# A change to a kernel

A Trainium2 kernel in raw Bass. Each change is traced through the code before it is run; then its result is given, and at the end why.

## The inputs

From the reference program:

~~~python
kernel_name = 'mk_flamingo_gated_d2_seqx_r8_be4e16'
~~~

The reference program's inputs, by name, type and shape:

~~~text
x: float32 [4, 512, 128]
ctx_1024: float32 [4, 77, 128]
mask_SxS2_ik0: int32 [512, 77]
g_xattn: float32 [2]
g_ffn: float32 [2]
L0_xattn_Wq: float32 [128, 128]
L0_xattn_Wkv: float32 [128, 256]
L0_xattn_Wo: float32 [128, 128]
L0_xattn_bo: float32 [128]
L0_ffn_Wr: float32 [128, 8]
L0_ffn_br: float32 [8]
L0_ffn_W1: float32 [8, 128, 256]
L0_ffn_b1: float32 [8, 256]
L0_ffn_W2: float32 [8, 256, 128]
L0_ffn_b2: float32 [8, 128]
L1_xattn_Wq: float32 [128, 128]
L1_xattn_bq: float32 [128]
L1_xattn_Wk: float32 [128, 128]
L1_xattn_bk: float32 [128]
L1_xattn_Wv: float32 [128, 128]
L1_xattn_bv: float32 [128]
L1_xattn_Wo: float32 [128, 128]
L1_xattn_bo: float32 [128]
L1_ffn_w_gate: float32 [8, 128]
L1_ffn_w_gate_proj: float32 [8, 256, 128]
L1_ffn_w_up_proj: float32 [8, 256, 128]
L1_ffn_w_down_proj: float32 [8, 128, 256]
~~~

## The kernel

This version passes the check below. Parts that the changes do not touch are left out, as marked.

~~~python
from contextlib import ExitStack
import concourse.bass as bass
from concourse import mybir
F32 = mybir.dt.float32
F32R = mybir.dt.float32r
BF16 = mybir.dt.bfloat16
I32 = mybir.dt.int32
ALU = mybir.AluOpType
ACT = mybir.ActivationFunctionType
AX = mybir.AxisListType
P = 128
D = 128
LAYERS = 2
NB, SEQ, KEYS = 4, 512, 77
TPB = SEQ // P
NT = NB * TPB
TOKENS = NB * SEQ
HEADS, HD = 16, 8
GROUPS, HPG = 4, 4
GK = HPG * KEYS
KT = 3
KROWS = 103
KSIZE = [min(KROWS, GK - KROWS * j) for j in range(KT)]
NS = KT * GROUPS
SCALE = float(HD) ** -0.5
EPS = 1e-5
E, HID = 8, 256
# ... lines 28 to 30 left out
SLOTS = 8
ROWS = 14
SHORT = 4
LAG_UP, LAG_DOWN, LAG_OUT = 1, 3, 4
CHOICES = [1, 2]
PARTS = 4
PART_NB = 2
PART_TOKENS = PART_NB * SEQ
TILES = [(PART_TOKENS * CHOICES[p // 2] + E * (P - 1)) // P for p in range(PARTS)]
FIRST = [sum(TILES[:p]) for p in range(PARTS)]
REGION = PART_TOKENS + P
# ... lines 42 to 48 stand in the diff
NOROW = 1 << 20
C_ID, C_COS, C_SIN = 0, P, P + SEQ
C_HM = C_SIN + SEQ
C_HMV = C_HM + HPG
C_U = C_HMV + KT * 32
C_DESC = C_U + P
C_EB = C_DESC + E
C_K128 = C_EB + E
C_LT = C_K128 + EXPERT_BLOCKS
C_J = C_LT + E * E
C_END = C_J + max(TILES)
# ... lines 60 to 63 left out
W_BQ = W_BR + E
W_BK = W_BQ + 1
W_END = W_BK + 1
SCORE_BANKS, RING = 2, 3
AUG_KEY = 32
AT = {
    "gather": 0, "results": 0, "stats": -26, "normalise": -25, "bias": 9, "maxima": -12, "turn": -22, "project": -20, "high": -19, "low": -19,
    "split": -3, "augment": -2, "weigh0": 5, "weigh1": 9, "weigh2": 13, "sums": 13, "den": 15, "widen": 15, "rden": 17,
# ... lines 72 to 77 stand in the diff
}
LAST = NS * (NB - 1)
SECOND = 95
RETURNED_FRONT = [
# ... lines 82 to 88 stand in the diff
UNITS_ALONE = [2] * 8
FRONT = {"stats", "normalise", "turn", "project", "high", "low"}
SECOND_FRONT = 6
TILE_AT = [51, 70, SECOND + 51, SECOND + 77]
WEIGHTS_AHEAD, ROWS_AHEAD = 5, 7
RETURN_AT = TILE_AT[2] + TILES[2] + LAG_OUT + 4
END = TILE_AT[3] + TILES[3] + LAG_OUT
STEPS = range(AT["stats"], END + 2 * NB + 1)
KEYS_AT = [-21, LAST + 12]
KEYS_SPREAD_AT = [-18, LAST + 14]
VALUES_AT = [[-2, -1, 0], [LAST + 26, LAST + 28, LAST + 30]]
BLOCKS_BY_ACT_AT = [-17, LAST + 25]
BLOCKS_BY_DVE_AT = [-17, LAST + 27]
SET_UP_AT = -14
MASK_AT = -5
def at_step(n, stage):
    l, b = divmod(n, NB)
    if l and stage in RETURNED_FRONT[b]:
# ... lines 107 to 112 stand in the diff
def score_tiles(k):
    return [(NB * l + (k - SECOND * l) // NS, (k - SECOND * l) % NS) for l in range(LAYERS) if 0 <= k - SECOND * l < NB * NS]
def max_units(k):
    found = []
    for n in range(LAYERS * NB):
        units = UNITS_ALONE if n == NB else UNITS
        i = k - at_step(n, "maxima")
        if 0 <= i < len(units):
            found += [(n, sum(units[:i]) + u) for u in range(units[i])]
    return found
def part_of(n):
    return n // PART_NB
def plans(k):
    return [p for p in range(PARTS) if at_step(PART_NB * p + PART_NB - 1, "plan") == k]
def tile_steps(k):
    return [(p, k - TILE_AT[p]) for p in range(PARTS) if 0 <= k - TILE_AT[p] <= TILES[p] - 1 + LAG_OUT]
def layer_of(j):
    return int(j >= FIRST[2])
def bcast(ap, axis, n):
    ap = ap.unsqueeze(axis)
    shape = list(ap.shape)
    shape[axis] = n
    return ap.broadcast_to(shape)
def two_layers(nc, x_in, ctx_in, ctxk_in, mask_in, gates_in, w0_in, w1_in, f0_in, f1_in, const_in, aug_in, ids_in, pad_in, out):
    w_in, f_in = [w0_in, w1_in], [f0_in, f1_in]
    with ExitStack() as ctx:
        def sb(name, shape, dt=F32):
            return ctx.enter_context(nc.sbuf_tensor(name, shape, dt))
        def pb(name):
# ... lines 142 to 148 stand in the diff
        ident = cst[:, C_ID:C_ID + P]
        cos, sin = cst[:, C_COS:C_COS + SEQ], cst[:, C_SIN:C_SIN + SEQ]
        hm = cst[:, C_HM:C_HM + HPG]
        hmv = cst[:, C_HMV:C_HMV + KT * 32].rearrange("p (j c) -> p j c", j=KT)
        desc, ebase = cst[:, C_DESC:C_DESC + E], cst[:, C_EB:C_EB + E]
        probs = sb("probs", [P, NS, SEQ])
        fw = sb("fw", [P, SLOTS, max(FW)])
        spare = probs[:, :, :].rearrange("p s c -> p (s c)")
# ... lines 157 to 159 left out
        pad = sb("pad", [P, PAY])
# ... lines 161 to 197 left out
        mv2 = sb("mv2", [P, TPB, 2])
        ve2 = sb("ve2", [P, TPB])
        rstd2 = sb("rstd2", [P, TPB])
        pay = [sb(f"pay{c}", [P, 2 * TPB, PAY]) for c in range(2)]
        nT2 = sb("nT2", [P, SEQ])
        lg = sb("lg", [P, TPB, E])
        lg2 = sb("lg2", [P, TPB, E])
        wt = sb("wt", [P, TPB, E])
        wm = sb("wm", [P, TPB])
# ... lines 207 to 212 stand in the diff
        expd = sb("expd", [P, TPB, E])
        se = sb("se", [P, TPB])
        re = sb("re", [P, TPB])
        rk = sb("rk", [P, TPB, E])
        ginv = sb("ginv", [P, TPB])
        slotf = sb("slotf", [P, TPB])
        slot = [sb(f"slot{c}", [P, NT], I32) for c in range(2)]
        gt = sb("gt", [P, E, EXPERT_BLOCKS])
        tiles = sb("tiles", [P, E])
        cumx = sb("cumx", [P, E, E])
        cum = sb("cum", [P, E])
        le = sb("le", [P, max(TILES), E])
        let = sb("let", [P, max(TILES), E])
        ej = sb("ej", [P, max(TILES)])
        kj = sb("kj", [P, max(TILES)])
        bj = sb("bj", [P, max(TILES)])
        meta = [sb(f"meta{p}", [1, 2, TILES[p]], I32) for p in range(PARTS)]
        pad_row = sb("pad_row", [1, E])
        pad_at = [sb(f"pad_at{p}", [1, E], I32) for p in range(PARTS)]
        xt = sb("xt", [P, ROWS, PAY])
# ... lines 233 to 243 left out
        zeros = xt[:, 0, 0:D]
        up_bank = ps_s
        turn_bank = [ps_n, ps_d]
        vtmp = [yin[0], [probs[:, NS // 2 + j, :] for j in range(KT)]]
# ... lines 248 to 256 left out
        padded, filled, s_zero = [None, None, sem("padded2"), sem("padded3")], [sem(f"filled{p}") for p in range(PARTS // 2)], sem("s_zero")
# ... lines 258 to 272 left out
        var2, rstd2_ok, nrm2_ok, pay_tr, nT2_ok = sem("var2"), sem("rstd2_ok"), sem("nrm2_ok"), sem("pay_tr"), sem("nT2_ok")
        pay2_ok = sem("pay2_ok")
        sh_ok, ex_ok, ohs_ok, slot_ok, scattered = sem("sh_ok"), sem("ex_ok"), sem("ohs_ok"), sem("slot_ok"), [sem(f"scattered{n}") for n in range(LAYERS * NB)]
        meta_ok = sem("meta_ok")
        s_dve, s_act, s_pool = sem("s_dve"), sem("s_act"), sem("s_pool")
        w_ld, r_ld = [sem(f"w_ld{i}") for i in range(SLOTS)], [sem(f"r_ld{i}") for i in range(ROWS)]
        f_bank, f_xT, f_up, f_hid = sem("f_bank"), sem("f_xT"), sem("f_up"), sem("f_hid")
        f_th, f_silu, f_y = sem("f_th"), sem("f_silu"), sem("f_y")
        f_put = [sem(f"f_put{i}") for i in range(ROWS)]
        y_ld = [[[sem(f"y_ld{l}_{b}_{c}") for c in range(CHOICES[l])] for b in range(NB)] for l in range(LAYERS)]
        x_ok, o_put = sem("x_ok"), sem("o_put")
# ... lines 284 to 289 stand in the diff
            def __init__(self, n=0):
                self.n = n
            def next(self):
                self.n += 1
                return self.n - 1
        def turn_step(p, t):
            return sum(TILES[q] + LAG_DOWN for q in range(p)) + t
# ... lines 297 to 303 left out
        def last_tiles(p):
            return range(FIRST[p] + TILES[p] - ROWS, FIRST[p] + TILES[p])
        def weights_of(j):
            return fw[:, j % SLOTS, :]
        def rows_of(j):
            return xt[:, j % ROWS, :]
        def return_at(b):
            return RETURN_AT + 3 * b if b < PART_NB else END + b
        @block.sync
        def _(sp):
# ... lines 314 to 327 left out
            def spread_q(n):
                if n >= 3:
                    sp.wait_ge(sc_full, NS * (n - 2))
# ... lines 331 to 337 left out
            def dummy_rows():
                sp.wait_ge(ld_pad, 16)
                for p in range(PARTS // 2, PARTS):
                    sp.dma_start(routed[p][DUMMY * P:(DUMMY + 1) * P, :], pad[:, :]).then_inc(padded[p], 16)
            def pad_rows(p):
                sp.wait_ge(pad_ok, p - PARTS // 2 + 1)
                _, offsets = nc.values_load_multi_w_load_instructions(
                    pad_at[p][0:1, :], engines=(mybir.EngineType.SP,), min_val=0, max_val=(DUMMY - 1) * P * PAY,
                    skip_runtime_bounds_check_because="no expert has more rows than a part has tokens")
                for e in range(E):
                    at = offsets[e]
                    sp.dma_start(routed[p].rearrange("k c -> (k c)")[bass.ds(at, P * PAY)].rearrange("(p c) -> p c", p=P), pad[:, :]).then_inc(padded[p], 16)
            weights_at, rows_from = [{}, {}, {}, {}], [{}, {}, {}, {}]
            def offsets(p, row, t, count, last):
                _, values = nc.values_load_multi_w_load_instructions(
                    meta[p][0:1, row, t:t + count], engines=(mybir.EngineType.SP,), min_val=0, max_val=last,
                    skip_runtime_bounds_check_because="plan clamps it")
                return {t + i: v for i, v in enumerate(values)}
            def load_weights(p, t):
                l, j = p // 2, FIRST[p] + t
                if t == 0:
                    sp.wait_ge(meta_ok, p + 1)
                    if p == 0:
                        for q in range(PARTS // 2):
                            sp.wait_ge(filled[q], 16)
                if t % SLOTS == 0:
                    weights_at[p].update(offsets(p, 0, t, min(SLOTS, TILES[p] - t), (E - 1) * P * FW[l]))
                if j >= SLOTS:
                    sp.wait_ge(f_y, j - SLOTS + 1)
# ... lines 367 to 374 stand in the diff
                    if p // 2:
                        sp.wait_ge(padded[p], 16 * (E + 1))
                if j >= ROWS:
# ... lines 378 to 384 stand in the diff
                sp.wait_ge(f_y, j + 1)
                sp.dma_start(tile_rows(p, t), rows_of(j)[:, 0:D]).then_inc(r_ld[j % ROWS], 16)
            def load_results(b):
                p = part_of(NB + b)
                if b % PART_NB == 0:
                    for j in last_tiles(p):
                        sp.wait_ge(*returned(j))
                    sp.wait_ge(pv_ok, KT * NB * LAYERS)
                for c in range(CHOICES[1]):
                    src = expert_out[c * TOKENS + b * SEQ:c * TOKENS + (b + 1) * SEQ, :].rearrange("(t p) d -> p t d", p=P)
                    if not c:
                        sp.wait_ge(x_ok, b + 1)
                    sp.dma_start(yin[c][b].rearrange("p (t c) -> p t c", c=D), src).then_inc(y_ld[1][b][c], 16)
# ... lines 398 to 400 left out
            for k in STEPS:
# ... lines 402 to 407 left out
                    if k == return_at(b) + 5:
                        store(b)
                for p in range(PARTS):
                    planned = at_step(PART_NB * p + PART_NB - 1, "plan")
                    if p < 2 and LAG_OUT <= k - TILE_AT[p] < TILES[p] + LAG_OUT:
                        keep_tile(p, k - TILE_AT[p] - LAG_OUT)
                    for t in range(TILES[p]):
# ... lines 415 to 421 stand in the diff
                    if n == 1:
                        sp.dma_start(w[1][:, :], w_in[1]).then_inc(ld_w[1], 16)
                        dummy_rows()
            sp.wait_ge(o_put, 16 * NB)
        @block.gpsimd
        def _(pool):
            chain = Count()
            def link(ins):
                ins.then_inc(s_pool, 1)
                pool.wait_ge(s_pool, chain.next() + 1)
# ... lines 432 to 436 left out
            for p in range(PARTS):
                last = nc.gpsimd.memset(run[p][:, 0, :], 0.0)
            last.then_inc(s_const, 1)
            def power(var, ve_, rstd_, done, n):
                pool.wait_ge(var, n + 1)
                link(nc.gpsimd.tensor_scalar(ve_[:, :], (mv if var is var1 else mv2)[:, :, 1], EPS, None, ALU.add))
                nc.gpsimd.tensor_tensor(rstd_[:, :], ve_[:, :], half[:, :], ALU.pow).then_inc(done, 1)
            def add_q(n):
# ... lines 445 to 447 left out
                nc.gpsimd.tensor_tensor(qr1[:, :], qr1[:, :], qr2[:, :], ALU.add).then_inc(q_ok, 1)
            def add_bias(n):
                l, b = divmod(n, NB)
                pool.wait_ge(s_tgbo, l + 1)
                pool.wait_ge(nrm_ok, n + 1)
                xb = x[:, b * TPB:(b + 1) * TPB, :]
                nc.gpsimd.tensor_tensor(xb, xb, bcast(tgbo[l][:, :], 1, TPB), ALU.add).then_inc(xb_ok, 1)
            def scatter(n, i):
                l, b = divmod(n, NB)
                if i == 0:
                    pool.wait_ge(slot_ok, n + 1)
                    if l == 0:
                        pool.wait_ge(filled[part_of(n)], 16)
                    if l:
                        pool.wait_ge(pay2_ok, n - NB + 1)
                for c in range(CHOICES[l]):
# ... lines 464 to 475 stand in the diff
            def put_tile(p, t):
                j = FIRST[p] + t
                pool.wait_ge(f_y, j + 1)
                pool.indirect_dma_start(
                    out=expert_out, out_offset=bass.IndirectOffsetOnAxis(ap=rows_of(j)[:, D:D + 1].bitcast(I32), axis=0),
                    in_=rows_of(j)[:, 0:D], in_offset=None, bounds_check=last_row, oob_is_err=False).then_inc(f_put[j % ROWS], 16)
            def gather(b):
                p = part_of(b)
                if b % PART_NB == 0:
# ... lines 485 to 488 left out
                for i in range(TPB):
                    t = b * TPB + i
                    pool.indirect_dma_start(
                        out=yin[0][b][:, i * D:(i + 1) * D], out_offset=None,
                        in_=routed[p], in_offset=bass.IndirectOffsetOnAxis(ap=slot[0][:, t:t + 1], axis=0)).then_inc(y_ld[0][b][0], 16)
            for k in STEPS:
                for n in due("project", k):
                    if n < NB:
                        add_q(n)
                for n in due("stats", k):
                    power(var1, ve, rstd, rstd1_ok, n)
                    if n == 0:
                        nc.gpsimd.memset(zeros, 0.0).then_inc(s_zero, 1)
                for n in due("bias", k):
                    add_bias(n)
                for n in due("stats2", k):
                    power(var2, ve2, rstd2, rstd2_ok, n)
# ... lines 506 to 508 left out
                for i in range(TPB):
                    for n in due(f"scatter{i}", k):
                        scatter(n, i)
                for n in due("gather", k):
                    if n >= NB:
                        gather(n - NB)
# ... lines 515 to 518 left out
        def _(act):
# ... lines 520 to 524 left out
            for c in range(2):
                nc.scalar.activation(select[:, c, :, 2 * c:2 * c + 2, :], bcast(ident.rearrange("p (g r) -> p g r", g=GROUPS), 2, 2), ACT.Copy).then_inc(s_select, 1)
# ... lines 527 to 535 left out
            def copy_augT(n):
                act.wait_ge(augt_tr, n + 1)
                if n >= 2:
                    act.wait_ge(sc_full, NS * (n - 1))
                nc.scalar.activation(augT[n % 2][:, :], ps_t[:, :], ACT.Copy).then_inc(augT_ok, 1)
            def exps(n, s):
                j, g = score_tile(s)
                act.wait_ge(sc_full, NS * n + s + 1)
                if n and g == 0:
                    act.wait_ge(pv_ok, KT * (n - 1) + j + 1)
                nc.scalar.activation(probs[0:KSIZE[j], s, :], ps_s[(NS * n + s) % SCORE_BANKS][0:KSIZE[j], :], ACT.Exp, scale=SCALE).then_inc(exp_ok, 1)
# ... lines 547 to 552 left out
            def widen_rd(n):
# ... lines 554 to 556 left out
                nc.scalar.activation(rdx[:, :].rearrange("p (q d) -> p q d", d=HD),
                                     bcast(rd[:, :, :].rearrange("p t h -> p (t h)"), 2, HD), ACT.Copy).then_inc(rdx_ok, 1)
            def copy_nT2(n):
                act.wait_ge(pay_tr, n + 1)
                nc.scalar.activation(nT2[:, :], ps_t[:, :], ACT.Copy).then_inc(nT2_ok, 1)
            def route_exp(n):
# ... lines 563 to 565 left out
                else:
                    nc.scalar.activation(se[:, :], shifted[:, :, 0], ACT.Exp).then_inc(ex_ok, 1)
# ... lines 568 to 571 left out
            def mask_keys(l):
                act.wait_ge(k_even, 2)
                act.wait_ge(k_odd, 2 + GROUPS * l)
                if l:
                    act.wait_ge(sc_full, NS * NB * l)
# ... lines 577 to 580 left out
            def relu(j):
                act.wait_ge(f_up, j + 1)
                for c in range(HC):
                    last = nc.scalar.activation(hid[j % 2][:, c, :], up_bank[j % 2][:, c * P:(c + 1) * P], ACT.Relu,
                                                bias=weights_of(j)[:, FW[0] - HC + c:FW[0] - HC + c + 1])
# ... lines 586 to 588 left out
                nc.scalar.activation(tanhs[j % 2], up_bank[j % 2][:, 0:HID], ACT.Tanh, scale=0.5).then_inc(f_th, 1)
            def read_turned(p, t):
                j, d = FIRST[p] + t, FIRST[p] + t - LAG_DOWN
                bank = turn_bank[t % 2]
                act.wait_ge(f_bank, turn_step(p, t) + 1)
                if t < TILES[p]:
                    nc.scalar.activation(xT[j % 2][:, :], bank[:, 0:P], ACT.Copy).then_inc(f_xT, 1)
                if t >= LAG_DOWN:
# ... lines 597 to 603 stand in the diff
                for p in range(PARTS // 2):
                    if k == FILL_AT[p]:
                        fill_rows(p)
                if k == MASK_AT:
                    act.wait_ge(mask_tr, 1)
                    nc.scalar.activation(maskT[:, :], ps_t[:, :], ACT.Copy).then_inc(maskT_ok, 1)
                for n in due("turn", k):
                    copy_nT(n)
                for n in due("high", k):
# ... lines 613 to 631 left out
                for p, t in tile_steps(k):
                    if p >= 2 and t < TILES[p] + LAG_DOWN:
                        read_turned(p, t)
                    if LAG_UP <= t < TILES[p] + LAG_UP:
                        (tanh if p >= 2 else relu)(FIRST[p] + t - LAG_UP)
        @block.tensor
        def _(pe):
# ... lines 639 to 661 left out
            def values(l, j):
# ... lines 663 to 667 left out
                for b in range(NB):
                    src = cx4[:, b, :, :].rearrange("p h k -> p (h k)")[:, KROWS * j:KROWS * j + KSIZE[j]]
                    last = nc.tensor.matmul(bank[0:KSIZE[j], b * D:(b + 1) * D], src, w[l][:, W_V:W_V + D], start=True, stop=True)
                last.then_inc(ring_full, 1)
            def transposes(src, done, read, value):
                if reader:
                    pe.wait_ge(*reader[-1])
                reader.append((read, value))
                for i in range(TPB):
                    last = nc.tensor.transpose(ps_t[:, i * P:(i + 1) * P], src(i), ident)
                last.then_inc(done, 1)
            def project(n):
# ... lines 680 to 701 left out
            def scores(n, s):
                l, b = divmod(n, NB)
                j, g = score_tile(s)
                k = NS * n + s
# ... lines 706 to 715 left out
            def weigh(n, j):
                l, b = divmod(n, NB)
                pe.wait_ge(exp_ok, NS * n + GROUPS * (j + 1))
# ... lines 719 to 734 left out
            def rden_to_dims(n):
                pe.wait_ge(rdx_ok, n + 1)
                transposes(lambda i: rdx[:, i * P:(i + 1) * P], rd_tr, att_ok, n + 1)
            def output(n):
                pe.wait_ge(att_ok, n + 1)
                bank = ring()
                for i in range(TPB):
                    last = nc.tensor.matmul(bank[:, i * D:(i + 1) * D], att[:, i * P:(i + 1) * P], w[n // NB][:, W_O:W_O + D], start=True, stop=True)
# ... lines 743 to 749 stand in the diff
                for i in range(TPB):
                    last = nc.tensor.matmul(bank[:, i * E:(i + 1) * E], nT2[:, i * P:(i + 1) * P], w[n // NB][:, W_R:W_R + E], start=True, stop=True)
                last.then_inc(ring_full, 1)
            def ranks(n):
                l, b = divmod(n, NB)
                pe.wait_ge(ohs_ok, n + 1)
                if n == 0:
                    pe.wait_ge(s_const, 1)
                bank = ring()
                nc.tensor.matmul(bank[:, 0:TPB * E], prefix16[:, :], ohs[:, :, :].rearrange("p t e -> p (t e)"), start=True, stop=False)
                for i in range(1, TPB):
                    nc.tensor.matmul(bank[:, i * E:TPB * E], ones16[:, :], ohs[:, 0:TPB - i, :].rearrange("p t e -> p (t e)"), start=False, stop=False)
                if n % PART_NB:
                    pe.wait_ge(run_ok, n)
                nc.tensor.matmul(bank[:, 0:TPB * E], ones16[:, :], bcast(run[part_of(n)][:, n % PART_NB, :], 1, TPB), start=False, stop=True).then_inc(ring_full, 1)
            def totals(p):
                pe.wait_ge(run_ok, PART_NB * (p + 1))
                nc.tensor.matmul(ring()[:, 0:E], ones16[:, :], run[p][:, PART_NB, :], start=True, stop=True).then_inc(ring_full, 1)
            def turn_and_down(p, t):
                l, j, d = p // 2, FIRST[p] + t, FIRST[p] + t - LAG_DOWN
                bank = turn_bank[t % 2]
                if t == 0 and p % 2 == 0:
                    pe.wait_ge(exp_ok, NS * NB * (l + 1))
# ... lines 773 to 776 left out
                if t < TILES[p]:
# ... lines 778 to 787 left out
            def up(p, j):
                pe.wait_ge(f_xT, j + 1)
                pe.wait_ge(w_ld[j % SLOTS], 16 * (j // SLOTS + 1))
# ... lines 791 to 794 left out
            for k in STEPS:
# ... lines 796 to 805 left out
                for n in due("ranks", k):
                    ranks(n)
                for p in plans(k):
                    totals(p)
                for n in due("project", k):
                    project(n)
# ... lines 812 to 824 left out
                for n in due("turn", k):
# ... lines 826 to 833 left out
                for p, t in tile_steps(k):
                    if t < TILES[p] + LAG_DOWN:
                        turn_and_down(p, t)
                    if LAG_UP <= t < TILES[p] + LAG_UP:
                        up(p, FIRST[p] + t - LAG_UP)
        @block.vector
        def _(dve):
            unit, chain = Count(), Count()
            def link(ins):
                ins.then_inc(s_dve, 1)
                dve.wait_ge(s_dve, chain.next() + 1)
# ... lines 845 to 848 left out
            def keys(l):
# ... lines 850 to 852 left out
                if l == 0:
                    nc.vector.tensor_tensor(kr1[:, :].rearrange(shape, b=NB), a.rearrange(shape, b=NB), bcast(cos[:, 0:KEYS], 1, NB),
                                            ALU.mult).then_inc(ring_used, 1)
                    a = ring()[:, 0:NB * KEYS]
                    nc.vector.tensor_tensor(kr2[:, :].rearrange(shape, b=NB), a.rearrange(shape, b=NB), bcast(sin[:, 0:KEYS], 1, NB),
                                            ALU.mult).then_inc(ring_used, 1)
                    dve.wait_ge(ring_used, unit.n)
                    link(nc.vector.tensor_tensor(kr1[:, :], kr1[:, :], kr2[:, :], ALU.add))
                else:
                    nc.vector.tensor_scalar(kr1[:, :], a, wl[:, W_BK:W_BK + 1], None, ALU.add).then_inc(ring_used, 1)
# ... lines 863 to 865 left out
                link(nc.vector.tensor_copy(khl[0][:, :], kr1[:, :]))
                link(nc.vector.tensor_tensor(khl[1][:, :], kr1[:, :], khl[0][:, :].bitcast(F32), ALU.subtract))
                dve.sem_inc(k_split, 1)
            def values(l, j):
                kk = KSIZE[j]
                if j == 0:
                    dve.wait_ge(ld_w[l], 16)
                    nc.vector.tensor_scalar(tgbo[l][:, :], w[l][:, W_BO:W_BO + D], tg[:, 2 * l:2 * l + 1], None, ALU.mult).then_inc(s_tgbo, 1)
# ... lines 874 to 877 left out
                link(nc.vector.tensor_tensor(vtmp[l][j][0:kk, :].rearrange("p (b c) -> p b c", b=NB), a[0:kk, :].rearrange("p (b c) -> p b c", b=NB),
                                             bcast(w[l][0:kk, W_BV:W_BV + D], 1, NB), ALU.add))
                dve.sem_inc(ring_used, 1)
                nc.vector.tensor_tensor(dst, vtmp[l][j][0:kk, :].rearrange("p (q c) -> p q c", c=32), bcast(hmv[0:kk, j, :], 1, NB * GROUPS), ALU.mult).then_inc(s_vb, 1)
            def take_keys(l):
                if l:
                    dve.wait_ge(pv_ok, KT * NB * l)
                for g in range(GROUPS) if l else range(1, GROUPS, 2):
# ... lines 886 to 891 left out
                    if l:
                        dve.wait_ge(k_odd, 2 + g + 1)
                        dve.sem_inc(ring_used, 1)
            def mask_keys(l):
                dve.wait_ge(k_even, 2)
                dve.wait_ge(k_odd, 2 + GROUPS * l)
                if l:
                    dve.wait_ge(sc_full, NS * NB * l)
                for h in range(HPG // 2, HPG):
                    last = nc.vector.tensor_scalar(ks_by_head[:, :, h * KEYS:(h + 1) * KEYS], ksp.rearrange("p (q k) -> p q k", k=KEYS),
                                                   hm[:, h:h + 1], None, ALU.mult)
                last.then_inc(ks_ok, 1)
            def set_up():
# ... lines 905 to 908 left out
                nc.vector.tensor_scalar(augt[1][:, :, AUG_KEY:AUG_KEY + KEYS], maski[:, :, :], 0.0, MASKED, ALU.is_equal, ALU.mult).then_inc(s_masked, 1)
            def statistics(src, st_, mv_, done):
                for i in range(TPB):
                    last = nc.vector.bn_stats(st_[:, i, :], src[:, i, :])
                link(last)
# ... lines 914 to 916 left out
            def normalise(src, dst, mv_, rstd_, done):
                for i in range(TPB):
                    last = nc.vector.tensor_scalar(dst(i), src[:, i, :], mv_[:, i, 0:1], rstd_[:, i:i + 1], ALU.subtract, ALU.mult)
                last.then_inc(done, 1)
            def xs(n):
                b = n % NB
                return x[:, b * TPB:(b + 1) * TPB, :]
            def front_stats(n):
# ... lines 925 to 928 left out
                statistics(xs(n), st, mv, var1)
            def front_normalise(n):
# ... lines 931 to 934 left out
                normalise(xs(n), lambda i: nrm[:, i, :], mv, rstd, nrm_ok)
            def rotate(n):
# ... lines 937 to 940 left out
                if n < NB:
                    nc.vector.tensor_tensor(qr1[:, :], a[:, :], cos, ALU.mult).then_inc(ring_used, 1)
                    a = ring()
                    nc.vector.tensor_tensor(qr2[:, :], a[:, :], sin, ALU.mult).then_inc(ring_used, 1)
                    dve.wait_ge(ring_used, unit.n)
                    dve.sem_inc(rot_ok, 1)
                else:
                    nc.vector.tensor_scalar(qr1[:, :], a[:, :], wl[:, W_BQ:W_BQ + 1], None, ALU.add).then_inc(ring_used, 1)
                    dve.wait_ge(ring_used, unit.n)
                    dve.sem_inc(q_ok, 1)
            def low_q(n):
                dve.wait_ge(qh_ok, n + 1)
                dve.wait_ge(q_ok, n + 1)
                nc.vector.tensor_tensor(qhl[1][n % 2][:, :], qr1[:, :], qhl[0][n % 2][:, :].bitcast(F32), ALU.subtract).then_inc(ql_ok, 1)
            def maxima(n, u):
                g, i = divmod(u, TPB)
                a = ring()
                nc.vector.tensor_reduce(negm[:, i, g * HPG:(g + 1) * HPG], a[:, 0:GK].rearrange("p (h k) -> p h k", h=HPG),
                                        AX.X, ALU.max, negate=True).then_inc(ring_used, 1)
            def split_max(n):
                l = n // NB
                at = augt[l]
# ... lines 963 to 967 left out
                if l:
                    link(nc.vector.tensor_scalar(negm[:, :, :], negm[:, :, :], CLAMP, None, ALU.min))
                link(nc.vector.tensor_copy(negmh[:, :, :], negm[:, :, :]))
                nc.vector.tensor_copy(at[:, :, 0:HEADS], negmh[:, :, :].bitcast(F32))
                nc.vector.tensor_tensor(at[:, :, HEADS:2 * HEADS], negm[:, :, :], negmh[:, :, :].bitcast(F32), ALU.subtract).then_inc(augt_ok, 1)
            def recip_den(n):
# ... lines 974 to 976 left out
                link(nc.vector.tensor_scalar(rd[:, :, :], ps_t[:, :].rearrange("p (t h d) -> p t h d", t=TPB, d=HD)[:, :, :, 0], 1e-30, None, ALU.max))
                nc.vector.reciprocal(rd[:, :, :], rd[:, :, :]).then_inc(rd_ok, 1)
            def weigh_out(n):
                dve.wait_ge(rd_tr, n + 1)
                dve.wait_ge(nd_ok, 2 * n + 2)
                nc.vector.tensor_tensor(att[:, :], ps_t[:, :], nums[:, :], ALU.mult).then_inc(att_ok, 1)
            def residual(n):
                l = n // NB
                a = ring()
                dve.wait_ge(xb_ok, n + 1)
                nc.vector.scalar_tensor_tensor(xs(n).rearrange("p t c -> p (t c)"), a[:, :], tg[:, 2 * l:2 * l + 1],
                                               xs(n).rearrange("p t c -> p (t c)"), ALU.mult, ALU.add).then_inc(ring_used, 1)
                dve.wait_ge(ring_used, unit.n)
# ... lines 990 to 998 stand in the diff
                link(nc.vector.tensor_tensor(wt[:, :, :], wt[:, :, :], bcast(desc, 1, TPB), ALU.mult))
                link(nc.vector.tensor_reduce(wm[:, :], wt[:, :, :], AX.X, ALU.max))
                link(nc.vector.tensor_tensor(one_hot[:, :, :], wt[:, :, :], bcast(wm[:, :], 2, E), ALU.is_equal))
            def choose(n):
                l, b = divmod(n, NB)
                a = ring()
# ... lines 1005 to 1015 stand in the diff
                    nc.vector.tensor_tensor(shifted[:, :, 0], mx[1][:, :], mx[0][:, :], ALU.subtract).then_inc(sh_ok, 1)
                    link(nc.vector.tensor_tensor(ohs[:, :, :], oh[0][:, :, :], oh[1][:, :, :], ALU.add))
                    src = ohs
                dve.sem_inc(ohs_ok, 1)
                link(nc.vector.tensor_reduce(tally[:, :], src[:, :, :].rearrange("p t e -> p e t"), AX.X, ALU.add))
                now = run[part_of(n)]
                nc.vector.tensor_tensor(now[:, n % PART_NB + 1, :], now[:, n % PART_NB, :], tally[:, :], ALU.add).then_inc(run_ok, 1)
            def label(n):
                l, b = divmod(n, NB)
                if n == NB:
                    dve.wait_ge(ld_i, 16)
                for c in range(CHOICES[l]):
                    nc.vector.tensor_copy(pay[c][:, pay_rows(n), D].bitcast(I32), ids[:, c, b * TPB:(b + 1) * TPB])
            def gate_and_slots(n):
                l, b = divmod(n, NB)
                now = slice(b * TPB, (b + 1) * TPB)
# ... lines 1032 to 1058 stand in the diff
                if l:
                    link(nc.vector.tensor_tensor(pad_row[:, :], a[0:1, 0:E], ebase[0:1, :], ALU.add))
                    nc.vector.tensor_scalar(pad_at[p][:, :], pad_row[:, :], float(PAY), None, ALU.mult).then_inc(pad_ok, 1)
                link(nc.vector.tensor_tensor(gt[:, :, :], bcast(a[:, 0:E], 2, EXPERT_BLOCKS), bcast(cst[:, C_K128:C_K128 + EXPERT_BLOCKS], 1, E), ALU.is_gt))
                dve.sem_inc(ring_used, 1)
# ... lines 1064 to 1078 stand in the diff
                nc.vector.scalar_tensor_tensor(silu[j % 2], tanhs[j % 2], 1.0, bank[:, 0:HID], ALU.add, ALU.mult).then_inc(f_silu, 1)
                dve.wait_ge(f_silu, j - FIRST[2] + 1)
                nc.vector.tensor_tensor(hid[j % 2][:, :, :].rearrange("p c t -> p (c t)"), silu[j % 2], bank[:, HID:2 * HID], ALU.mult).then_inc(f_hid, 1)
            def read_turned(p, t):
                j, d = FIRST[p] + t, FIRST[p] + t - LAG_DOWN
                bank = turn_bank[t % 2]
                dve.wait_ge(f_bank, turn_step(p, t) + 1)
                if t < TILES[p]:
                    nc.vector.tensor_copy(xT[j % 2][:, :], bank[:, 0:P]).then_inc(f_xT, 1)
                if t >= LAG_DOWN:
                    nc.vector.tensor_tensor(rows_of(d)[:, 0:D], bank[:, P:P + D], weights_of(d)[:, 2 * HID:2 * HID + D], ALU.add).then_inc(f_y, 1)
            def add_results(l, b):
                if l == 0:
                    dve.wait_ge(y_ld[0][b][0], 16 * TPB)
                    for i in range(TPB):
                        t = b * TPB + i
                        last = nc.vector.scalar_tensor_tensor(x[:, t, :], yin[0][b][:, i * D:(i + 1) * D], gates0[:, t:t + 1], x[:, t, :], ALU.mult, ALU.add)
                    last.then_inc(x_ok, 1)
                    return
                dst = xs(b).rearrange("p t c -> p (t c)")
                for c in range(CHOICES[l]):
                    dve.wait_ge(y_ld[l][b][c], 16)
                    last = nc.vector.tensor_tensor(dst, dst, yin[c][b], ALU.add)
                    if c < CHOICES[l] - 1:
                        link(last)
                last.then_inc(x_ok, 1)
            for k in STEPS:
# ... lines 1106 to 1113 left out
                for n in due("ranks", k):
                    gate_and_slots(n)
                for p in plans(k):
                    plan(p)
                for n in due("project", k):
                    rotate(n)
                for n in due("low", k):
# ... lines 1121 to 1141 left out
                for n in due("stats2", k):
                    statistics(xs(n), st2, mv2, var2)
                for n in due("results", k):
# ... lines 1145 to 1147 left out
                for n in due("stats", k):
                    front_stats(n)
                for n in due("normalise", k):
# ... lines 1151 to 1155 left out
                for p, t in tile_steps(k):
                    if p < 2 and t < TILES[p] + LAG_DOWN:
                        read_turned(p, t)
                    if p >= 2 and LAG_UP <= t < TILES[p] + LAG_UP:
# ... lines 1160 to 1163 left out
def _constants():
    import numpy as np
    c = np.zeros((P, C_END), np.float32)
# ... lines 1167 to 1174 left out
    aug = np.zeros((P, GROUPS, GK), np.float32)
# ... lines 1176 to 1189 left out
    c[:, C_J:C_END] = np.arange(max(TILES))
    token = np.arange(P)[:, None] + P * np.arange(NT)[None, :]
    ids = np.stack([token, token + TOKENS], 1).astype(np.int32)
    pad = np.zeros((P, PAY), np.float32)
    pad[:, D] = np.full(P, NOROW, np.int32).view(np.float32)
    return c, aug.reshape(P, -1), ids, pad
def kernel(**a):
# ... lines 1197 to 1203 left out
    zero = np.zeros(D, np.float32)
# ... lines 1205 to 1211 left out
    w1 = attention(a["L1_xattn_Wq"], a["L1_xattn_Wk"], a["L1_xattn_Wv"], a["L1_xattn_Wo"], a["L1_xattn_bq"], a["L1_xattn_bk"],
                   a["L1_xattn_bv"], a["L1_xattn_bo"], a["L1_ffn_w_gate"].T, np.zeros(E, np.float32))
# ... lines 1214 to 1231 left out
    aps = {k: nc.dram_tensor(k, v.shape, mybir.dt.from_np(v.dtype), kind="ExternalInput").ap() for k, v in arrays.items()}
    out = nc.dram_tensor("out", (P, NT, D), F32, kind="ExternalOutput").ap()
    two_layers(nc, **aps, out=out)
    r = run_bass_kernel_spmd(nc, [arrays], core_ids=[0])
    got = r.results[0]["out"]
    return np.ascontiguousarray(got.transpose(1, 0, 2).reshape(NB, SEQ, D))
~~~

## The check

Each version is built for the chip and then run in the instruction-level simulator with its race detector on. The run must end, and the outputs must be finite and agree with the reference within bounds. A version can fail by a data race, a semaphore race, a deadlock, NaN or inf, wrong values, a read of memory that it has not written, or a refusal by the build. The simulator fills memory that was never written with NaN and refuses most reads of bytes that still belong to an earlier tile.

## Change 1, to the kernel above

~~~diff
--- before.py
+++ after.py
@@ -42,7 +42,7 @@
 BLOCKS = REGION // P
 EXPERT_BLOCKS = PART_TOKENS // P
 DUMMY = E * BLOCKS
-FILL_AT = [1, 14]
+FILL_AT = [1, 2]
 PAY = D + 2
 ROW = [D, PAY]
 FW = [2 * HID + D + HC, 3 * HID]
@@ -72,6 +72,7 @@
     "output": 18, "stats2": 19, "normalise2": 23, "turn2": 23, "router": 25, "route_exp": 26, "ranks": 28,
     "plan": 30, "scatter0": 29, "scatter1": 31, "scatter2": 34, "scatter3": 35,
 }
+PLANNED = {"ranks": 27, "plan": 28}
 TAIL = {
     "den": 14, "widen": 14, "rden": 15, "output": 16, "stats2": 17, "normalise2": 18, "turn2": 19, "router": 20, "route_exp": 21,
     "ranks": 22, "plan": 23, "scatter0": 23, "scatter1": 23, "scatter2": 24, "scatter3": 24,
@@ -82,7 +83,7 @@
     {"gather": 70, "results": 77, "stats": 77, "normalise": 78, "turn": 79, "project": 80, "high": 81, "low": 81, "maxima": 85,
      "split": 93, "augment": 93},
     {"gather": 73, "results": 82, "stats": 82, "normalise": 83, "turn": 85, "project": 87, "high": 88, "low": 88},
-    {"gather": 90, "results": 99, "stats": 99, "normalise": 100, "turn": 101, "project": 102, "high": 103, "low": 103},
+    {"gather": 90, "results": 99, "stats": 99, "normalise": 101, "turn": 102, "project": 103, "high": 104, "low": 104},
     {"gather": 93, "results": 104},
 ]
 UNITS = [1, 2, 2, 2, 1, 2, 2, 2, 1, 1]
@@ -107,6 +108,10 @@
         return RETURNED_FRONT[b][stage]
     if l == 0 and b == 1 and stage in FRONT:
         return SECOND_FRONT + AT[stage]
+    if l == 0 and stage.startswith("scatter"):
+        return at_step(b // PART_NB * PART_NB + PART_NB - 1, "plan") + 1 + 2 * (b % PART_NB) + int(stage[-1]) // 2
+    if n == PART_NB - 1 and stage in PLANNED:
+        return NS * b + PLANNED[stage]
     return SECOND * l + NS * b + (TAIL[stage] if b == NB - 1 and stage in TAIL else AT[stage])
 def due(stage, k):
     return [n for n in range(LAYERS * NB) if at_step(n, stage) == k]
@@ -142,7 +147,7 @@
             return ctx.enter_context(nc.psum_tensor(name, [P, 512], F32))
         def sem(name):
             return ctx.enter_context(nc.semaphore(name))
-        routed = [nc.dram_tensor(f"routed{p}", ((DUMMY + (1 if p // 2 else TILES[p])) * P, ROW[p // 2]), F32, kind="Internal").ap() for p in range(PARTS)]
+        routed = [nc.dram_tensor(f"routed{p}", ((DUMMY + 1 if p // 2 else TILES[p]) * P, ROW[p // 2]), F32, kind="Internal").ap() for p in range(PARTS)]
         expert_out = nc.dram_tensor("expert_out", (CHOICES[1] * TOKENS, D), F32, kind="Internal").ap()
         x = sb("x", [P, NT, D])
         cst = sb("cst", [P, C_END])
@@ -207,6 +212,11 @@
         mx = [sb(f"mx{i}", [P, TPB]) for i in range(2)]
         oh = [sb(f"oh{i}", [P, TPB, E], BF16) for i in range(2)]
         ohs = sb("ohs", [P, TPB, E], BF16)
+        chosen = sb("chosen", [P, PART_NB, TPB, E], BF16)
+        place = sb("place", [P, PART_NB, TPB])
+        first_row = sb("first_row", [P, E])
+        moved = sb("moved", [P, PART_NB * TPB, E])
+        offset = sb("offset", [P, PART_NB * TPB])
         run = [sb(f"run{p}", [P, PART_NB + 1, E], BF16) for p in range(PARTS)]
         tally = sb("tally", [P, E])
         shifted = sb("shifted", [P, TPB, E])
@@ -284,6 +294,8 @@
         block = ctx.enter_context(nc.Block())
         def pay_rows(n):
             return slice((n % 2) * TPB, (n % 2 + 1) * TPB)
+        def pay_of(n):
+            return pay[0 if n >= NB else part_of(n)]
         def score_tile(s):
             return s // GROUPS, s % GROUPS
         class Count:
@@ -367,8 +379,8 @@
                 sp.dma_start(weights_of(j)[:, 0:FW[l]], f_in[l].rearrange("e p f -> (e p f)")[bass.ds(weights_at[p][t], P * FW[l])].rearrange("(p f) -> p f", p=P)).then_inc(w_ld[j % SLOTS], 16)
             def load_rows(p, t):
                 j = FIRST[p] + t
-                if t % SLOTS == 0:
-                    rows_from[p].update(offsets(p, 1, t, min(SLOTS, TILES[p] - t), (DUMMY + (0 if p // 2 else TILES[p] - 1)) * P * ROW[p // 2]))
+                if p // 2 and t % SLOTS == 0:
+                    rows_from[p].update(offsets(p, 1, t, min(SLOTS, TILES[p] - t), DUMMY * P * PAY))
                 if t == 0:
                     for n in range(PART_NB * p, PART_NB * (p + 1)):
                         sp.wait_ge(scattered[n], 16 * TPB * CHOICES[p // 2])
@@ -378,7 +390,9 @@
                     sp.wait_ge(*returned(j - ROWS))
                 sp.dma_start(rows_of(j)[:, 0:ROW[p // 2]], tile_rows(p, t)).then_inc(r_ld[j % ROWS], 16)
             def tile_rows(p, t):
-                size = P * ROW[p // 2]
+                if p // 2 == 0:
+                    return routed[p][t * P:(t + 1) * P, :]
+                size = P * PAY
                 return routed[p].rearrange("k c -> (k c)")[bass.ds(rows_from[p][t], size)].rearrange("(p c) -> p c", p=P)
             def keep_tile(p, t):
                 j = FIRST[p] + t
@@ -415,7 +429,7 @@
                         if k == max(planned, TILE_AT[p] + t - WEIGHTS_AHEAD):
                             load_weights(p, t)
                     for t in range(TILES[p]):
-                        if k == TILE_AT[p] + max(-1, t - ROWS_AHEAD):
+                        if k == TILE_AT[p] + max(-5 if p % 2 else -1, t - ROWS_AHEAD):
                             load_rows(p, t)
                 for n in due("low", k):
                     spread_q(n)
@@ -464,12 +478,11 @@
                     t = b * TPB + i
                     pool.indirect_dma_start(
                         out=routed[part_of(n)], out_offset=bass.IndirectOffsetOnAxis(ap=slot[c][:, t:t + 1], axis=0),
-                        in_=pay[c][:, (b % 2) * TPB + i, 0:ROW[l]], in_offset=None).then_inc(scattered[n], 16)
+                        in_=(pay[c] if l else pay_of(n))[:, (b % 2) * TPB + i, 0:ROW[l]], in_offset=None).then_inc(scattered[n], 16)
             def second_copy(n):
                 at = pay_rows(n)
                 pool.wait_ge(nrm2_ok, n + 1)
-                if n >= NB + 2:
-                    pool.wait_ge(scattered[n - 2], 16 * TPB * CHOICES[1])
+                pool.wait_ge(scattered[n - 2], 16 * TPB * CHOICES[(n - 2) // NB])
                 nc.gpsimd.tensor_copy(pay[1][:, at, 0:D], pay[0][:, at, 0:D]).then_inc(pay2_ok, 1)
             last_row = pool.alloc_register("last_row")
             pool.reg_mov(last_row, CHOICES[1] * TOKENS - 1)
@@ -597,7 +610,7 @@
                     nc.scalar.activation(rows_of(d)[:, 0:D], bank[:, P:P + D], ACT.Copy, scale=rows_of(d)[:, D + 1:D + 2]).then_inc(f_y, 1)
             def fill_rows(p):
                 act.wait_ge(s_zero, 1)
-                act.dma_start(routed[p].rearrange("(k p) c -> p k c", p=P), bcast(zeros, 1, DUMMY + TILES[p])).then_inc(filled[p], 16)
+                act.dma_start(routed[p].rearrange("(k p) c -> p k c", p=P), bcast(zeros, 1, TILES[p])).then_inc(filled[p], 16)
             for k in STEPS:
                 for n, s in score_tiles(k):
                     exps(n, s)
@@ -743,7 +756,7 @@
                 last.then_inc(ring_full, 1)
             def routed_T(n):
                 pe.wait_ge(nrm2_ok, n + 1)
-                transposes(lambda i: pay[0][:, (n % 2) * TPB + i, 0:D], pay_tr, nT2_ok, n + 1)
+                transposes(lambda i: pay_of(n)[:, (n % 2) * TPB + i, 0:D], pay_tr, nT2_ok, n + 1)
             def router(n):
                 pe.wait_ge(nT2_ok, n + 1)
                 bank = ring()
@@ -990,9 +1003,10 @@
             def normalise2(n):
                 dve.wait_ge(rstd2_ok, n + 1)
                 dve.wait_ge(var2, n + 1)
-                if n >= 2:
-                    dve.wait_ge(scattered[n - 2], 16 * TPB * CHOICES[(n - 2) // NB])
-                normalise(xs(n), lambda i: pay[0][:, (n % 2) * TPB + i, 0:D], mv2, rstd2, nrm2_ok)
+                if n >= NB:
+                    m = n - NB if n < NB + 2 else n - 2
+                    dve.wait_ge(scattered[m], 16 * TPB * CHOICES[m // NB])
+                normalise(xs(n), lambda i: pay_of(n)[:, (n % 2) * TPB + i, 0:D], mv2, rstd2, nrm2_ok)
             def best(src, m, one_hot):
                 link(nc.vector.tensor_reduce(m[:, :], src[:, :, :], AX.X, ALU.max))
                 link(nc.vector.tensor_tensor(wt[:, :, :], src[:, :, :], bcast(m[:, :], 2, E), ALU.is_equal))
@@ -1005,11 +1019,12 @@
                 link(nc.vector.tensor_tensor(lg[:, :, :], a[:, 0:TPB * E].rearrange("p (t e) -> p t e", t=TPB),
                                              bcast(w[l][:, W_BR:W_BR + E], 1, TPB), ALU.add))
                 dve.sem_inc(ring_used, 1)
-                best(lg, mx[0], oh[0])
+                first = oh[0] if l else chosen[:, b % PART_NB, :, :]
+                best(lg, mx[0], first)
                 if l == 0:
                     nc.vector.tensor_tensor(shifted[:, :, :], lg[:, :, :], bcast(mx[0][:, :], 2, E), ALU.subtract).then_inc(sh_ok, 1)
-                    link(nc.vector.tensor_copy(ohs[:, :, :], oh[0][:, :, :]))
-                    src = oh[0]
+                    link(nc.vector.tensor_copy(ohs[:, :, :], first))
+                    src = ohs
                 else:
                     link(nc.vector.scalar_tensor_tensor(lg2[:, :, :], oh[0][:, :, :], MASKED, lg[:, :, :], ALU.mult, ALU.add))
                     best(lg2, mx[1], oh[1])
@@ -1032,27 +1047,39 @@
                 scale = tg[:, 2 * l + 1:2 * l + 2]
                 gcol = [pay[c][:, pay_rows(n), D + 1] for c in range(2)] if l else [gates0[:, now]]
                 picked, row = (wt, lg2), (slotf, wm)
+                if l == 0:
+                    picked, row = (wt,), (place[:, b % PART_NB, :],)
                 dve.wait_ge(ex_ok, n + 1)
                 a = ring()
                 if l == 0:
                     nc.vector.tensor_reduce(se[:, :], expd[:, :, :], AX.X, ALU.add)
+                    link(nc.vector.tensor_copy(rk[:, :, :], a[:, 0:TPB * E].rearrange("p (t e) -> p t e", t=TPB)))
                 else:
                     nc.vector.tensor_scalar(re[:, :], se[:, :], 1.0, None, ALU.add)
-                link(nc.vector.tensor_tensor(rk[:, :, :], a[:, 0:TPB * E].rearrange("p (t e) -> p t e", t=TPB), bcast(ebase, 1, TPB), ALU.add))
+                    link(nc.vector.tensor_tensor(rk[:, :, :], a[:, 0:TPB * E].rearrange("p (t e) -> p t e", t=TPB), bcast(ebase, 1, TPB), ALU.add))
                 dve.sem_inc(ring_used, 1)
                 nc.vector.reciprocal(ginv[:, :], (re if l else se)[:, :])
                 for c in range(CHOICES[l]):
-                    last = nc.vector.tensor_tensor(picked[c][:, :, :], rk[:, :, :], oh[c][:, :, :], ALU.mult)
+                    last = nc.vector.tensor_tensor(picked[c][:, :, :], rk[:, :, :], oh[c][:, :, :] if l else chosen[:, b % PART_NB, :, :], ALU.mult)
                 link(last)
                 nc.vector.tensor_scalar(gcol[0], ginv[:, :], scale, 0.5 if l else 1.0, ALU.mult, ALU.mult)
                 for c in range(CHOICES[l]):
                     last = nc.vector.tensor_reduce(row[c][:, :], picked[c][:, :, :], AX.X, ALU.add)
                 link(last)
-                if l:
-                    nc.vector.tensor_tensor(gcol[1], gcol[0], se[:, :], ALU.mult)
+                if l == 0:
+                    return
+                nc.vector.tensor_tensor(gcol[1], gcol[0], se[:, :], ALU.mult)
                 for c in range(CHOICES[l]):
                     last = nc.vector.tensor_copy(slot[c][:, now], row[c][:, :])
                 last.then_inc(slot_ok, 1)
+            def close_ranks(p):
+                link(nc.vector.tensor_tensor(first_row[:, :], cum[:, :], tiles[:, :], ALU.subtract))
+                link(nc.vector.tensor_scalar(first_row[:, :], first_row[:, :], float(P), None, ALU.mult))
+                link(nc.vector.tensor_tensor(moved[:, :, :], chosen[:, :, :, :].rearrange("p b t e -> p (b t) e"), bcast(first_row[:, :], 1, PART_NB * TPB), ALU.mult))
+                link(nc.vector.tensor_reduce(offset[:, :], moved[:, :, :], AX.X, ALU.add))
+                at = slice(p * PART_NB * TPB, (p + 1) * PART_NB * TPB)
+                nc.vector.tensor_tensor(slot[0][:, at], offset[:, :], place[:, :, :].rearrange("p b t -> p (b t)"), ALU.add).then_inc(slot_ok, 1)
+                dve.sem_inc(slot_ok, PART_NB - 1)
             def plan(p):
                 l, nt = p // 2, TILES[p]
                 a = ring()
@@ -1064,15 +1091,21 @@
                 link(nc.vector.tensor_reduce(tiles[:, :], gt[:, :, :], AX.X, ALU.add))
                 link(nc.vector.tensor_tensor(cumx[:, :, :], bcast(tiles[:, :], 1, E), cst[:, C_LT:C_LT + E * E].rearrange("p (e f) -> p e f", e=E), ALU.mult))
                 link(nc.vector.tensor_reduce(cum[:, :], cumx[:, :, :], AX.X, ALU.add))
+                if l == 0:
+                    close_ranks(p)
                 jj = cst[:, C_J:C_J + nt]
                 link(nc.vector.tensor_tensor(le[:, 0:nt, :], bcast(cum[:, :], 1, nt), bcast(jj, 2, E), ALU.is_le))
+                if l == 0:
+                    link(nc.vector.tensor_reduce(ej[:, 0:nt], le[:, 0:nt, :], AX.X, ALU.add))
+                    nc.vector.tensor_scalar(meta[p][0:1, 0, :], ej[0:1, 0:nt], float(E - 1), float(P * FW[l]), ALU.min, ALU.mult).then_inc(meta_ok, 1)
+                    return
                 nc.vector.tensor_tensor(let[:, 0:nt, :], le[:, 0:nt, :], bcast(tiles[:, :], 1, nt), ALU.mult)
                 link(nc.vector.tensor_reduce(ej[:, 0:nt], le[:, 0:nt, :], AX.X, ALU.add))
                 link(nc.vector.tensor_reduce(kj[:, 0:nt], let[:, 0:nt, :], AX.X, ALU.add))
                 link(nc.vector.tensor_tensor(kj[:, 0:nt], jj, kj[:, 0:nt], ALU.subtract))
                 link(nc.vector.scalar_tensor_tensor(bj[:, 0:nt], ej[:, 0:nt], float(BLOCKS), kj[:, 0:nt], ALU.mult, ALU.add))
                 nc.vector.tensor_scalar(meta[p][0:1, 0, :], ej[0:1, 0:nt], float(E - 1), float(P * FW[l]), ALU.min, ALU.mult)
-                nc.vector.tensor_scalar(meta[p][0:1, 1, :], bj[0:1, 0:nt], float(DUMMY + (0 if l else nt - 1)), float(P * ROW[l]), ALU.min, ALU.mult).then_inc(meta_ok, 1)
+                nc.vector.tensor_scalar(meta[p][0:1, 1, :], bj[0:1, 0:nt], float(DUMMY), float(P * PAY), ALU.min, ALU.mult).then_inc(meta_ok, 1)
             def hidden(j):
                 dve.wait_ge(f_th, j - FIRST[2] + 1)
                 bank = up_bank[j % 2]
~~~

### Trace

1. Hunks in order.
 - FILL_AT[1] goes from 14 to 2.
 - PLANNED is added, and at_step sends n = 1 to it. Layer-0 scatter stages now follow "plan".
 - RETURNED_FRONT[2] stages from "normalise" on move one step later.
 - routed[0..1] shrink to TILES[p]*P rows; routed[2..3] keep (DUMMY+1)*P.
 - New SBUF: chosen, place, first_row, moved, offset.
 - pay_of(n) selects pay[part] in layer 0.
 - load_rows/tile_rows use static offsets for p < 2, and odd parts may load from step -5.
 - scatter, second_copy, routed_T and normalise2 change their pay buffers and waits.
 - fill_rows fills TILES[p] blocks.
 - choose writes its one-hot to chosen. gate_and_slots leaves place and returns without a slot. close_ranks(p) writes slot[0] and raises slot_ok. plan writes only meta row 0 in layer 0.

2. Steps for part 0. NS = 12. For n = 1: router at 12+25 = 37, route_exp 38, ranks 39, plan 40. `at_step(...,"plan") + 1 + 2*(b%2) + int//2` gives scatter(0) at 41, 41, 42, 42 and scatter(1) at 43, 43, 44, 44. For part 1, plan is 36+23 = 59 and the scatters are 60 to 63. load_rows(1,0) runs at 70-5 = 65 and waits for scattered[2] and [3]. Nothing there waits for a later stage. The ring users ranks/totals and gate/plan move together on PE and DVE because both use due() and plans(); the within-step order of the omitted loops cannot be checked.

3. Does routed fit? TILES[0] = (1024+8*127)//128 = 15. The tile counts of eight experts total at most 15, so rows 0..1919 exist. close_ranks computes `cum - tiles`, then times P. meta takes ej as the count of `cum <= j`, so cum is inclusive and cum-tiles is the first tile of an expert. Row = first_row + rank. Could the dropped ebase have hidden a -1? In layer 1, `pad_row = a + ebase` puts padding straight after the last row, and that would erase a real row with such an offset. So rank is a plain exclusive prefix and the sum is right.

4. Does anything read meta row 1 for p < 2? load_rows takes offsets only `if p // 2`, and tile_rows returns `routed[p][t*P:(t+1)*P, :]`. load_weights reads row 0, written before meta_ok rises. No unwritten bytes are read.

5. pay reuse. n = 0, 1 write pay[0] rows 0..3 and 4..7; n = 2, 3 write pay[1] likewise. normalise2(4) takes m = 0 and normalise2(5) m = 1, each waiting for 16*4*1 = 64. normalise2(6) takes m = 4 at 16*4*2 = 128. second_copy(4) waits for scattered[2] at 64 and second_copy(6) for scattered[4] at 128. Layer-0 scatter reads columns 0:128, while label and gcol write columns 128 and 129. The overwrites are all covered.

6. chosen, place and ohs across parts. choose(2) at 24+25 = 49 overwrites chosen[:,0], last read by `moved` in close_ranks(0) under link at 40. place is rewritten by gate(2) at 52, after many links on DVE. ohs is read by PE in ranks(n), and gate(n) consumes that ring bank before choose(n+1): gate(0) at 28, choose(1) at 37. In choose, `src = ohs` is read after link. These close.

7. Row slots of the earlier loads. At step 65, load_rows(1,0..2) covers j = 15, 16, 17 and waits for returned(1..3); keep_tile(0,3) was issued at 51+3+4 = 58. load_rows(3,·) at 167 follows scatter(7) at 155. No cycle. The fill at step 2 needs s_zero, raised in the "stats" step of n = 0 at -26; xt row 0 is next loaded from step 50, after load_weights(0,0) waits for filled[q].

8. The slot_ok protocol. Previously each n did `last.then_inc(slot_ok, 1)` on the last copy. Now close_ranks ends:
 `nc.vector.tensor_tensor(slot[0][:, at], ...).then_inc(slot_ok, 1)`
 `dve.sem_inc(slot_ok, PART_NB - 1)`.
 Count after plan(0): 1 + 1 = 2; after plan(1): 4. scatter(0) waits for slot_ok >= 1, scatter(1) for >= 2, scatter(2) for >= 3, scatter(3) for >= 4. The totals are right. Is the bare sem_inc ordered after the tensor_tensor? There is no link and no wait between them. The Trainium skill's PSUM page says that sequencer instructions, semaphore operations among them, wait only for earlier instructions to be dispatched, not finished, so such an increment is no completion signal.

9. Consequence by hand. DVE dispatches the add, and the sequencer can then raise slot_ok from 0 to 1 while the add is still running. `pool.wait_ge(slot_ok, 1)` in scatter(0) is met by that increment or by the add's own, whichever lands first. Does another wait order it? The remaining wait in scatter(0) is filled[0], which comes from an ACT DMA of step 1. Nothing else on Pool touches slot. So the indirect DMA can read slot[0][:, 0:1] before it is written. At n = 2 the wait for 3 repeats this; at n = 1 and n = 3 the waits for 2 and 4 need both increments and are sound.

10. Comparison with the other bare increments. `dve.sem_inc(k_split, 1)`, `ohs_ok` and `ring_used` each follow a link(), and `rot_ok`/`q_ok` follow `dve.wait_ge(ring_used, unit.n)`. Every other one printed has its producers complete first. Only the new slot_ok increment lacks such a wait, and the next link, on `le`, stands after it.

11. Space grows by 128+32+32+256+32 = 480 bytes per partition, plus padding if any. The new DVE operands are SBUF tensors starting at partition 0, and slot as an int32 output of fp32 inputs resembles the earlier copy into it.

12. Weighing. Routing arithmetic, buffers and steps hold. The one fault is slot_ok: two unordered increments, either of which can satisfy the wait for 1 (and for 3). That is met at the first scatter as a semaphore race; the unordered read of slot is the data race behind it. The forecast is the semaphore race.

Verdict before the run: it fails with a semaphore race (chance of passing: 8 in 100).

### Result

The version failed with a semaphore race.

~~~text
SemaphoreRace: Pool (I-1274) waits for semaphore $182 slot_ok >= 1, which can be met by DVE (I-5179) (incremented it to 1) and also by DVE (I-5180) (incremented it to 2): on hardware the wait may pass after either.
~~~

## Trying a fix

Steps 8 and 9 found it: "slot_ok >= 1" belongs to Pool (I-1274), likely the first scatter. DVE (I-5179), "incremented it to 1", fits the add's then_inc; DVE (I-5180), "incremented it to 2", fits the bare sem_inc. Both must follow the add's completion.

~~~diff
--- before.py
+++ after.py
@@ -1079,6 +1079,6 @@
                 link(nc.vector.tensor_reduce(offset[:, :], moved[:, :, :], AX.X, ALU.add))
                 at = slice(p * PART_NB * TPB, (p + 1) * PART_NB * TPB)
-                nc.vector.tensor_tensor(slot[0][:, at], offset[:, :], place[:, :, :].rearrange("p b t -> p (b t)"), ALU.add).then_inc(slot_ok, 1)
-                dve.sem_inc(slot_ok, PART_NB - 1)
+                link(nc.vector.tensor_tensor(slot[0][:, at], offset[:, :], place[:, :, :].rearrange("p b t -> p (b t)"), ALU.add))
+                dve.sem_inc(slot_ok, PART_NB)
             def plan(p):
                 l, nt = p // 2, TILES[p]
~~~

The link makes DVE wait for the add, and one increment then raises slot_ok by 2, so a wait for 1 or 2 has a single source and finds slot written. The totals stay 2 and 4, and layer 1 still starts at 5. s_dve gains one increment with its own wait, and no space is added. An increment of 2 by the sequencer is new here, and the first fault may have hidden another in the omitted lines; both risks look moderate. Chance of passing: 80 in 100.

The patched version passed the check.

The pass confirms that `slot_ok` no longer races at the layer-0 scatters and that the simulator met no second fault; the patched version was not run on a chip. The patch cures the fault and keeps the whole change. It also makes the `le` instruction after `close_ranks` wait for the `slot` add, whose result it does not read. The other place to mend is the wait in `scatter`, with one engine-attached increment per layer-0 `plan`.

## Why change 1 failed

The deciding rule is from the Trainium skill's PSUM page: sequencer semaphore operations wait only for earlier engine instructions to be dispatched, so a bare increment with no wait or drain between it and the engine instruction does not signal completion. Before the change each n had one increment, on its last slot copy. By that rule the result on a chip could be wrong: the scatter may use slot values not yet written and send rows to the wrong place.

The trace in hindsight. The forecast was right. Steps 8 and 9 decided it. Two side remarks are false. Step 9 says "Nothing else on Pool touches slot", but `gather` on Pool reads `slot[0][:, t:t + 1]` as its offsets; it does not order the scatter. Step 10 says `ring_used` bare increments "each follow a link()"; the one in `take_keys` follows `dve.wait_ge(k_odd, 2 + g + 1)`. Step 3's exclusive prefix is inferred, as the contents of `prefix16` are left out, and step 6 places `choose` through left-out lines. The pass of the patched version, with these parts unchanged, supports the routing and buffer steps in the simulator.

To carry over. When one engine instruction's increment of 1 is topped up with a bare `sem_inc` to keep old wait counts, and no wait stands between the two, check whether any wait is for a count above the total before both and below the total after both. If so, and no drain stands between the two either, the bare increment can release it before the data is written.
